# A change to a kernel

A Trainium2 kernel in Tile for eight cores. Each change is traced through the code before it is run; then its result is given, and at the end why.

## The inputs

From the reference program:

~~~python
kernel_name = 'mk_recurrent_d1_jaxref_r2_12dc44'
~~~

The reference program's inputs, by name, type and shape, before any split over the cores:

~~~text
L0_attn_x: bfloat16 [4, 1024, 1024]
L0_attn_qkv_w: bfloat16 [3072, 1024]
L0_attn_qkv_norm_w: bfloat16 [1024]
L0_attn_proj_w: bfloat16 [1024, 1024]
L0_attn_proj_norm_w: bfloat16 [1024]
L0_attn_norm_w: bfloat16 [1024]
L0_attn_s: bfloat16 [16]
L0_ffn_weight: bfloat16 [1024, 1024]
L0_ffn_bias: bfloat16 [1024]
~~~

## The kernel

This version passes the check below. Lines that stand in the diff are not repeated here, as marked.

~~~python
import concourse.bass as bass
from concourse import mybir
from concourse.libnrt import (
    PhysicalAddress,
    get_dma_mask_from_physical,
    logical_to_physical_core_id,
)
from concourse.kernels.custom_comms.operand import DstId, remote_transfer
from concourse.masks import make_identity
F32 = mybir.dt.float32
BF = mybir.dt.bfloat16
U16 = mybir.dt.uint16
ALU = mybir.AluOpType
AF = mybir.ActivationFunctionType
AX = mybir.AxisListType
ET = mybir.EngineType
EPS32 = 1.1920928955078125e-07
NSTEP = 8
def input_shard_spec():
    hg = ("core_b", "hbm")
    return {
        "L0_attn_x": ("core_a", None, None),
        "L0_attn_proj_w": (hg, None),
        "L0_attn_norm_w": (hg,),
        "L0_attn_proj_norm_w": (hg,),
        "L0_attn_s": (hg,),
        "L0_ffn_weight": (hg, None),
        "L0_ffn_bias": (hg,),
    }
def _peers(arm):
    first = arm.logical - arm.logical % 8
    phys = [
        logical_to_physical_core_id(first + r, arm.node_id_4, trn_type="TRN2")
        for r in range(8)
    ]
    return arm.logical % 8, phys
def _split(me, dsts, total):
    per, taken, out = total // len(dsts), 0, []
    for d in dsts:
        free = get_dma_mask_from_physical(me, d) & ~taken
        mine = [e for e in range(16) if free >> e & 1][:per]
        assert len(mine) == per
        m = sum(1 << e for e in mine)
        taken |= m
        out.append(m)
    return out
def kernel(tc, ins, outs):
    with tc.manual_schedule():
        _body(tc, ins, outs)
def _body(tc, ins, outs):
    nc = tc.nc
    x = ins["L0_attn_x"]
    qkv_w = ins["L0_attn_qkv_w"]
    proj_w = ins["L0_attn_proj_w"]
    ffn_w = ins["L0_ffn_weight"]
    out = outs[0]
    V, S, G, T = nc.vector, nc.scalar, nc.gpsimd, nc.tensor
    pools = []
    def pool(**kw):
        p = tc.tile_pool(**kw)
        pools.append(p)
# ... lines 62 to 71 stand in the diff
    psM = pool(name="psM", bufs=2, space=bass.MemoryType.PSUM)
    psS = pool(name="psS", bufs=2, space=bass.MemoryType.PSUM)
# ... lines 74 to 98 stand in the diff
    nc.scalar.dma_start(out=vec[0:8, :], in_=ins["L0_attn_qkv_norm_w"][:].rearrange("(k p) -> k p", p=128))
# ... lines 100 to 105 stand in the diff
    V.memset(onesb[:], 1.0)
    mhalf = sb([128, 4], F32, "mhalf")
    V.memset(mhalf[:], -0.5)
    ident = sb([128, 128], BF, "ident")
    make_identity(nc, ident[:])
    iota_t = sb([128, 128], F32, "iota_t")
    G.iota(iota_t[:], pattern=[[1, 128]], base=0, channel_multiplier=0, allow_small_or_imprecise_dtypes=True)
    diff = sb([128, 128], F32, "diff")
    G.iota(diff[:], pattern=[[1, 128]], base=0, channel_multiplier=-1, allow_small_or_imprecise_dtypes=True)
# ... lines 115 to 137 stand in the diff
            V.bn_stats(out=st[:, i, :], in_=xt[rnd, bb][:, i * 512:(i + 1) * 512])
        mv = small.tile([128, 2], F32, name="mv")
        V.bn_aggr(out=mv[:], in_=st[:])
        a = small.tile([128, 2], F32, name="xa")
        V.tensor_scalar(out=a[:, 0:1], in0=mv[:, 1:2], scalar1=1.0 + EPS32, scalar2=EPS32 * 1e-5, op0=ALU.mult, op1=ALU.add)
        V.tensor_scalar(out=a[:, 1:2], in0=mv[:, 1:2], scalar1=1e-5, scalar2=None, op0=ALU.add)
        ap = small.tile([128, 2], F32, name="xap")
        G.tensor_tensor(out=ap[:], in0=a[:], in1=mhalf[:, 0:2], op=ALU.pow)
        return mv, a, ap
    def ln_apply(rnd, bb, stats):
        mv, a, ap = stats
        h = hpool.tile([128, 1024], BF, name="h")
# ... lines 150 to 160 stand in the diff
        for k in range(8):
# ... lines 162 to 216 stand in the diff
    V.tensor_scalar(out=s_neg[:], in0=cps[:, 0, 0, 0:4], scalar1=-1.0, scalar2=None, op0=ALU.mult)
    sc_neg = sb([128, 2], F32, "sc_neg")
    sv = s_neg[:].rearrange("p (a b) -> p a b", b=2)
    V.tensor_copy(out=sc_neg[0:64, :], in_=sv[0:64, :, 0])
    V.tensor_copy(out=sc_neg[64:128, :], in_=sv[64:128, :, 1])
    lamq = sb([128, 2, 128], BF, "lamq")
    lamT = sb([128, 2], F32, "lamT")
    mask = sb([128, 4, 128], F32, "mask")
    lamr = sb([128, 4], F32, "lamr")
    for h in range(4):
        S.activation(out=mask[:, h, :], in_=diff[:], func=AF.Exp, scale=s_neg[:, h:h + 1])
    for p in range(2):
# ... lines 229 to 286 stand in the diff
        G.memset(t[:], 0.0)
        QB.append(t)
        t = sb([128, 2, 4, 128], BF, "VP%d" % i)
        G.memset(t[:], 0.0)
        VP.append(t)
        t = sb([128, 2, 2, 128], BF, "SB%d" % i)
# ... lines 293 to 359 stand in the diff
        qv = qb[:].rearrange("q p b h t -> q (p b) h t")
        V.tensor_copy(out=qv[0:64, :, 0, :], in_=pv[0:64])
        S.copy(out=qv[64:128, :, 1, :], in_=pv[64:128])
# ... lines 363 to 386 stand in the diff
            for p in range(2):
                T.matmul(ps[:, 2 * p:2 * p + 2, :], lhsT=kt[:, p, bb * 128:(bb + 1) * 128],
                         rhs=qb[:, p, bb, :, :], start=True, stop=True)
            sps.append(ps)
        if not last:
            kps = psT.tile([128, 8, 128], BF, name="psT")
            for bb in range(2):
                for p in range(2):
                    T.transpose(kps[:, bb * 2 + p, :], kt[:, p, bb * 128:(bb + 1) * 128], ident[:])
        st["pr"] = []
        for bb in range(2):
            pm = work.tile([128, 4, 128], BF, name="pm", bufs=3)
            V.tensor_tensor(out=pm[:], in0=sps[bb][:], in1=mask[:], op=ALU.mult)
            st["pr"].append(pm)
        if not last:
            kr = work.tile([128, 2, 4, 64], BF, name="kr")
# ... lines 403 to 419 stand in the diff
        for bb in range(2):
            for p in range(2):
                rhs = bass.AP(vp.tensor, vp[:].offset + bb * 512 + p * 256, [vp[:].ap[0], [192, 2], [1, 64]])
                T.matmul(kvp[:, bb, p, :], lhsT=kr[:, bb, 2 * p:2 * p + 2, :].rearrange("q h d -> q (h d)"),
                         rhs=rhs, start=True, stop=True)
# ... lines 425 to 437 stand in the diff
            sl = slice(64 * hh, 64 * hh + 64)
            kvs = kvp[sl, :, :, 64 * hh:64 * hh + 64]
            if c == 0:
                V.tensor_copy(out=s_new[sl], in_=kvs)
            else:
                V.tensor_tensor(out=s_new[sl], in0=kvs, in1=st["dec"][sl], op=ALU.add)
    def kv_post(c):
        s_new, sb_new = S32[c % 2], SB[c % 2]
        for hh in range(2):
            sl = slice(64 * hh, 64 * hh + 64)
            G.tensor_copy(out=sb_new[sl, :, :, 64 * hh:64 * hh + 64], in_=s_new[sl])
        dec = small.tile([128, 2, 2, 64], F32, name="dec", bufs=2)
        G.tensor_tensor(out=dec[:], in0=s_new[:], in1=lamT[:].unsqueeze(1).unsqueeze(3).to_broadcast([128, 2, 2, 64]),
                        op=ALU.mult)
        st["dec"] = dec
    def stats_mm(c):
        sq = st["sq"]
        sps = psS.tile([128, 2, 2], F32, name="sc")
        for bb in range(2):
            for p in range(2):
                T.matmul(sps[:, bb, :], lhsT=sq[:, p, bb, :], rhs=stw[:, p, :], start=p == 0, stop=p == 1)
        spf = sps[:].rearrange("q b s -> q (b s)")
        ysend = st["ysend"]
# ... lines 461 to 477 stand in the diff
        fs = small.tile([128, 2], F32, name="fs")
        for bb in range(2):
            V.tensor_scalar(out=fs[:, bb:bb + 1], in0=hT[c][bb][:, 1024:1025], scalar1=1.0, scalar2=None, op0=ALU.mult)
            V.scalar_tensor_tensor(out=fs[:, bb:bb + 1], in0=hT[c][bb][:, 1025:1026], scalar=fs[:, bb:bb + 1],
                                   in1=meff[:, 1:2], op0=ALU.add, op1=ALU.mult)
        zf = work.tile([128, 2, 256], F32, name="zf")
# ... lines 484 to 601 stand in the diff
~~~

## The check

Each version is built for the chip and then run in the instruction-level simulator with its race detector on. The run must end, and the outputs must be finite and agree with the reference within bounds. A version can fail by a data race, a semaphore race, a deadlock, NaN or inf, wrong values, a read of memory that it has not written, or a refusal by the build. The simulator fills memory that was never written with NaN and refuses most reads of bytes that still belong to an earlier tile. Tile gives a tile its slot at its first write; tiles of one tag take their slots in the order in which the code first writes them, while other ready work may be reordered; a deadlock over slots is found when the kernel is built.

## Change 1, to the kernel above

~~~diff
--- before.py
+++ after.py
@@ -62,10 +62,11 @@
         return p.__enter__()
     const = pool(name="const", bufs=1)
     wpool = pool(name="wpool", bufs=1)
-    xin = pool(name="xin", bufs=4)
+    xin = pool(name="xin", bufs=1)
     hpool = pool(name="hpool", bufs=2)
     small = pool(name="small", bufs=4)
     zpool = pool(name="zpool", bufs=2)
+    wkeep = pool(name="wkeep", bufs=1)
     wtmp_cm = tc.tile_pool(name="wtmp", bufs=1)
     wtmp = wtmp_cm.__enter__()
     psT = pool(name="psT", bufs=2, space=bass.MemoryType.PSUM)
@@ -74,25 +75,9 @@
     psO = pool(name="psO", bufs=1, space=bass.MemoryType.PSUM)
     def sb(shape, dt=F32, name=None):
         return const.tile(shape, dt, name=name)
-    hg = nc.sync.partition_id() % 4
-    xt = {}
-    def load_x(rnd, bb):
-        t = xin.tile([128, 1024], BF, name="xt")
-        nc.sync.dma_start(out=t[:], in_=x[bb, bass.ds(hg * 128 + rnd * 512, 128), :])
-        xt[rnd, bb] = t
-    wn = [wtmp.tile([128, 2, 1024], BF, name="wn%d" % j) for j in range(5)]
-    def load_qkv(j):
-        nc.sync.dma_start(out=wn[j][:],
-                          in_=qkv_w[bass.ds(hg * 256 + j * 1024, 256), :].rearrange("(a p) d -> p a d", p=128))
-    load_x(0, 0)
-    load_qkv(0)
-    load_qkv(1)
-    load_qkv(2)
-    load_x(0, 1)
-    nc.sync.dma_start(out=wn[3][:], in_=ffn_w[:, :].rearrange("(a p) d -> p a d", p=128))
-    nc.sync.dma_start(out=wn[4][:], in_=proj_w[:, :].rearrange("(a p) d -> p a d", p=128))
-    load_x(1, 0)
-    load_x(1, 1)
+    wn = [(wtmp if j < 3 else wkeep).tile([128, 2, 1024], BF, name="wn%d" % j) for j in range(5)]
+    ffn_v = ffn_w[:, :].rearrange("(a p) d -> p a d", p=128)
+    nc.scalar.dma_start(out=wn[3][:, 0, :], in_=ffn_v[:, 0, :])
     s_row = sb([1, 4], BF, "s_row")
     nc.scalar.dma_start(out=s_row[:], in_=ins["L0_attn_s"][:].unsqueeze(0))
     vec = sb([12, 128], BF, "vec")
@@ -100,6 +85,24 @@
     nc.scalar.dma_start(out=vec[8:10, :], in_=ins["L0_attn_norm_w"][:].rearrange("(k p) -> k p", p=128))
     nc.scalar.dma_start(out=vec[10:12, :], in_=ins["L0_attn_proj_norm_w"][:].rearrange("(k p) -> k p", p=128))
     bias_bc = sb([128, 256], BF, "bias_bc")
+    hg = nc.sync.partition_id() % 4
+    xt = {}
+    def load_x(rnd, bb):
+        t = xin.tile([128, 1024], BF, name="xt%d" % bb)
+        nc.sync.dma_start(out=t[:], in_=x[bb, bass.ds(hg * 128 + rnd * 512, 128), :])
+        xt[rnd, bb] = t
+    def load_qkv(j):
+        nc.sync.dma_start(out=wn[j][:],
+                          in_=qkv_w[bass.ds(hg * 256 + j * 1024, 256), :].rearrange("(a p) d -> p a d", p=128))
+    load_x(0, 0)
+    nc.sync.dma_start(out=wn[3][:, 1, :], in_=ffn_v[:, 1, :])
+    load_qkv(0)
+    load_qkv(1)
+    load_x(0, 1)
+    load_qkv(2)
+    nc.sync.dma_start(out=bias_bc[:], in_=ins["L0_ffn_bias"][:].partition_broadcast(128))
+    bg_v = nc.vector.partition_id() // 4
+    bg_s = nc.scalar.partition_id() // 4
     ones = sb([128, 128], F32, "ones")
     V.memset(ones[:], 1.0)
     onesb = sb([128, 128], BF, "onesb")
@@ -115,23 +118,54 @@
     rev = sb([128, 1], F32, "rev")
     G.iota(rev[:], pattern=[[1, 1]], base=128, channel_multiplier=-1, allow_small_or_imprecise_dtypes=True)
     V.tensor_scalar(out=diff[:], in0=diff[:], scalar1=0.0, scalar2=None, op0=ALU.max)
-    mallA = sb([1, 8, 2], F32, "mallA")
-    mallB = sb([1, 8, 2], F32, "mallB")
+    mall = [sb([1, 8, 2], F32, "mall%d" % i) for i in range(3)]
     hT = [[wpool.tile([128, 1028], BF, name="hT%d_%d" % (c, bb)) for bb in range(2)] for c in range(NSTEP)]
-    yall = [sb([128, 4, 520], BF, "yall%d" % c) for c in range(NSTEP)]
+    LAST = NSTEP - 1
+    yall = [sb([128, 4, 520], BF, "yall%d" % c) for c in range(LAST)]
+    yl = [sb([128, 4, 264], BF, "yl%d" % bb) for bb in range(2)]
     dpool = pool(name="dpool", bufs=1, space=bass.MemoryType.DRAM)
-    obuf = [sb([128, 8, 2, 256], BF, "obuf%d" % c) if c >= NSTEP - 2 else dpool.tile([4, 128, 1024], BF, name="obuf%d" % c)
-            for c in range(NSTEP)]
+    obuf = [dpool.tile([4, 128, 1024], BF, name="obuf%d" % c) for c in range(LAST)]
+    ol = [sb([128, 8, 256], BF, "ol%d" % bb) for bb in range(2)]
     groups = [list(range(8))]
+    nsem = [3, 2 * NSTEP, NSTEP + 1, NSTEP + 1, 3 + 4 + 2 * (NSTEP + 1)]
     col = tc.collective(
-        replica_groups=groups, sems=2 + 4 * NSTEP,
-        shared_outs=[mallA[:], mallB[:]] + [t[:] for h in hT for t in h] + [t[:] for t in yall] + [t[:] for t in obuf])
+        replica_groups=groups, sems=sum(nsem),
+        shared_outs=[t[:] for t in mall] + [t[:] for h in hT for t in h] + [t[:] for t in yall + yl + obuf + ol])
     cc = col.__enter__()
-    sems = list(cc.sems)
-    sem_a, sem_b = sems[0:2]
-    sem_h = [sems[2 + 2 * c:4 + 2 * c] for c in range(NSTEP)]
-    sem_y = sems[2 + 2 * NSTEP:2 + 3 * NSTEP]
-    sem_o = sems[2 + 3 * NSTEP:]
+    free_sems = list(cc.sems)
+    def take(n):
+        r = free_sems[:n]
+        del free_sems[:n]
+        return r
+    sem_m = take(3)
+    sem_h = [take(2) for c in range(NSTEP)]
+    sem_y = take(NSTEP + 1)
+    sem_o = take(NSTEP + 1)
+    unsettled = {}
+    def sent(key, slot, n, src):
+        unsettled[key] = (slot, n, src)
+    def settle(key):
+        if key in unsettled:
+            slot, n, src = unsettled.pop(key)
+            cc.wait_inc(slot, n, acquire_for_writing=[src], block_collective=True)
+    def mean_send(i, src):
+        (slot,) = take(1)
+        inc = cc.remote_dma_broadcast_einops(mall[i][:], src, remote_sem=sem_m[i], repeat="R p f -> S p R f", local_sem=slot)
+        sent(("m", i), slot, nc.gpsimd.remote_dma_broadcast_local_sem_inc, src)
+        cc.wait_inc(sem_m[i], inc, acquire=[mall[i][:]])
+    def group_send(key, src, dst_of, sem_of):
+        (slot,) = take(1)
+        for arm in tc.SwitchCoreId([ET.Pool], n=256):
+            r, phys = _peers(arm)
+            me, g0 = phys[r], r - r % 4
+            dsts = phys[g0:g0 + 4]
+            tr = []
+            for d, m in zip(dsts, _split(me, dsts, 16)):
+                pa = PhysicalAddress.from_phys(d)
+                tr.append(remote_transfer(dst_ids=[DstId(rid=pa.rid, pnc=pa.pnc)], dma_engine_mask=m,
+                                          remote_sem=sem_of(r % 4).sem, src=src, dst=dst_of(r % 4)))
+            cc.remote_dma_fused(tr, local_sem=slot)
+        sent(key, slot, 16, src)
     def ln_stats(rnd, bb):
         st = small.tile([128, 2, 6], F32, name="st")
         for i in range(2):
@@ -150,11 +184,11 @@
         V.tensor_scalar(out=h[:], in0=xt[rnd, bb][:], scalar1=mv[:, 0:1], scalar2=ap[:, 0:1],
                         op0=ALU.subtract, op1=ALU.mult)
         hs = hpool.tile([128, 1028], BF, name="hsend")
-        ic = small.tile([128, 1], F32, name="xic")
-        V.tensor_scalar(out=ic[:], in0=ap[:, 1:2], scalar1=a[:, 0:1], scalar2=ap[:, 0:1], op0=ALU.mult, op1=ALU.mult)
-        V.tensor_copy(out=hs[:, 1024:1025], in_=ic[:])
-        V.tensor_tensor(out=hs[:, 1025:1026], in0=ic[:], in1=hs[:, 1024:1025], op=ALU.subtract)
-        G.memset(hs[:, 1026:1028], 0.0)
+        ic = small.tile([128, 2], F32, name="xic")
+        V.tensor_scalar(out=ic[:, 0:1], in0=ap[:, 1:2], scalar1=a[:, 0:1], scalar2=ap[:, 0:1], op0=ALU.mult, op1=ALU.mult)
+        V.tensor_copy(out=hs[:, 1024:1025], in_=ic[:, 0:1])
+        V.tensor_tensor(out=hs[:, 1025:1026], in0=ic[:, 0:1], in1=hs[:, 1024:1025], op=ALU.subtract)
+        V.memset(hs[:, 1026:1028], 0.0)
         return h, hs
     def h_transpose(h):
         ps = psT.tile([128, 8, 128], BF, name="psT")
@@ -162,55 +196,59 @@
             T.transpose(ps[:, k, :], h[:, k * 128:(k + 1) * 128], ident[:])
         return ps
     def send_h(rnd, bb, hs):
-        for arm in tc.SwitchCoreId([ET.Pool], n=256):
-            r, phys = _peers(arm)
-            me, g0 = phys[r], r - r % 4
-            dsts = phys[g0:g0 + 4]
-            c = r % 4 + 4 * rnd
-            tr = []
-            for d, m in zip(dsts, _split(me, dsts, 16)):
-                pa = PhysicalAddress.from_phys(d)
-                tr.append(remote_transfer(dst_ids=[DstId(rid=pa.rid, pnc=pa.pnc)], dma_engine_mask=m,
-                                          remote_sem=sem_h[c][bb].sem, src=hs[:], dst=hT[c][bb][:]))
-            cc.remote_dma_fused(tr)
+        group_send(("h", rnd, bb), hs[:], lambda g: hT[g + 4 * rnd][bb][:], lambda g: sem_h[g + 4 * rnd][bb])
         for g in range(4):
             cc.wait_inc(sem_h[g + 4 * rnd][bb], 4, acquire=[hT[g + 4 * rnd][bb][:]])
-    wT = [wpool.tile([128, 8, 256], BF, name="wT%d" % j) for j in range(5)]
+    wq = wpool.tile([128, 8, 256], BF, name="wq")
+    wkv = wpool.tile([128, 8, 512], BF, name="wkv")
+    wf = wpool.tile([128, 8, 256], BF, name="wf")
+    wp = wpool.tile([128, 8, 256], BF, name="wp")
+    wT = [wq[:], wkv[:, :, 0:256], wkv[:, :, 256:512], wf[:], wp[:]]
     wabs = {}
     def w_and(j):
-        t = wtmp.tile([128, 2048], BF, name="wabs", bufs=2)
-        V.tensor_scalar(out=t[:].bitcast(U16), in0=wn[j][:].rearrange("p a d -> p (a d)").bitcast(U16),
+        t = wkeep.tile([128, 1024], BF, name="wabs", bufs=2)
+        V.tensor_scalar(out=t[:].bitcast(U16), in0=wn[j][:, bass.ds(bg_v, 1), :].rearrange("p a d -> p (a d)").bitcast(U16),
                         scalar1=0x7FFF, scalar2=None, op0=ALU.bitwise_and)
         wabs[j] = t
     def w_sum(j, dst, first, last):
-        for i in range(16):
+        for i in range(8):
             T.matmul(dst, lhsT=wabs[j][:, i * 128:(i + 1) * 128], rhs=onesb[:, 0:1],
-                     start=first and i == 0, stop=last and i == 15)
+                     start=first and i == 0, stop=last and i == 7)
     def w_tr(j, a):
         ps = psT.tile([128, 8, 128], BF, name="psT")
         for k in range(8):
             T.transpose(ps[:, k, :], wn[j][:, a, k * 128:(k + 1) * 128], ident[:])
         return ps
     def w_ev(j, a, ps, eng):
+        dst = wT[j][:, :, a * 128:(a + 1) * 128]
         if eng is S:
-            S.copy(out=wT[j][:, :, a * 128:(a + 1) * 128], in_=ps[:])
+            S.copy(out=dst, in_=ps[:])
         else:
-            V.tensor_copy(out=wT[j][:, :, a * 128:(a + 1) * 128], in_=ps[:])
-    def w_q1(j, inv, eng):
-        z = zpool.tile([128, 8, 256], BF, name="z")
-        if eng is S:
-            S.activation(out=z[:], in_=wT[j][:], func=AF.Copy, scale=inv, bias=192.0)
-        else:
-            V.tensor_scalar(out=z[:], in0=wT[j][:], scalar1=inv, scalar2=192.0, op0=ALU.mult, op1=ALU.add)
-        return z
-    def w_q2(j, z, nw):
-        V.tensor_scalar(out=z[:], in0=z[:], scalar1=-192.0, scalar2=-1.0, op0=ALU.add, op1=ALU.max)
-        if nw is None:
-            V.tensor_scalar(out=wT[j][:], in0=z[:], scalar1=1.0, scalar2=None, op0=ALU.min)
-        else:
-            for k in range(8):
-                V.tensor_scalar(out=wT[j][:, k, :], in0=z[:, k, :], scalar1=1.0, scalar2=nw[:, k:k + 1],
-                                op0=ALU.min, op1=ALU.mult)
+            V.tensor_copy(out=dst, in_=ps[:])
+    def z_act(z, w, inv):
+        S.activation(out=z, in_=w, func=AF.Copy, scale=inv, bias=192.0)
+    def z_dve(z, w, inv):
+        V.tensor_scalar(out=z, in0=w, scalar1=inv, scalar2=192.0, op0=ALU.mult, op1=ALU.add)
+    def z_low(z):
+        V.tensor_scalar(out=z, in0=z, scalar1=-192.0, scalar2=-1.0, op0=ALU.add, op1=ALU.max)
+    def z_high(w, z):
+        V.tensor_scalar(out=w, in0=z, scalar1=1.0, scalar2=None, op0=ALU.min)
+    def z_high_nw(w, z, nw):
+        for k in range(8):
+            V.tensor_scalar(out=w[:, k, :], in0=z[:, k, :], scalar1=1.0, scalar2=nw[:, k:k + 1], op0=ALU.min, op1=ALU.mult)
+    def new_z():
+        return zpool.tile([128, 8, 512], BF, name="z")
+    def mean_in2(i):
+        ps = psS.tile([128, 16], F32, name="sc")
+        T.matmul(ps[:], lhsT=ones[0:1, :], rhs=mall[i][:].rearrange("p r f -> p (r f)"), start=True, stop=True)
+        tot = sb([128, 2], F32, "tot%d" % i)
+        V.tensor_reduce(out=tot[:], in_=ps[:].rearrange("p (r f) -> p f r", f=2), axis=AX.X, op=ALU.add)
+        return tot
+    def mean_in(i, lo):
+        T.matmul(pacc[:, lo:lo + 16], lhsT=ones[0:1, :], rhs=mall[i][:].rearrange("p r f -> p (r f)"), start=True, stop=True)
+        tot = sb([128, 2], F32, "tot%d" % i)
+        V.tensor_reduce(out=tot[:], in_=pacc[:, lo:lo + 16].rearrange("p (r f) -> p f r", f=2), axis=AX.X, op=ALU.add)
+        return tot
     cps = psO.tile([128, 2, 2, 128], F32, name="ops")
     T.matmul(cps[:, 0, 0, 0:4], lhsT=onesb[0:1, :], rhs=s_row[:], start=True, stop=True)
     s_neg = sb([128, 4], F32, "s_neg")
@@ -229,58 +267,79 @@
         S.activation(out=lamq[:, p, :], in_=iota_t[:], func=AF.Exp, scale=sc_neg[:, p:p + 1])
     S.activation(out=lamT[:], in_=sc_neg[:], func=AF.Exp, scale=128.0)
     S.activation(out=lamr[:], in_=s_neg[:], func=AF.Exp, scale=rev[:, 0:1])
+    pacc = psO.tile([128, 512], F32, name="kvps")
+    meff = sb([128, 3], F32, "meff")
+    minv = sb([128, 3], F32, "minv")
+    msend = [sb([1, 2], F32, "msend%d" % i) for i in range(3)]
+    part = sb([128, 4], F32, "part")
+    for t in msend:
+        V.memset(t[:], 0.0)
+    f0 = w_tr(3, 0)
+    w_ev(3, 0, f0, V)
     st00 = ln_stats(0, 0)
-    w_and(0)
-    pacc = psO.tile([128, 512], F32, name="kvps")
-    q0 = w_tr(0, 0)
-    q1 = w_tr(0, 1)
-    w_sum(0, pacc[:, 0:1], True, False)
-    w_ev(0, 0, q0, V)
+    f1 = w_tr(3, 1)
+    w_ev(3, 1, f1, S)
+    w_and(3)
+    w_sum(3, pacc[:, 1:2], True, True)
     h00, hs00 = ln_apply(0, 0, st00)
+    V.tensor_copy(out=part[:, 1:2], in_=pacc[:, 1:2])
     hp = h_transpose(h00)
-    w_ev(0, 1, q1, V)
+    T.matmul(cps[0:1, 0, 1, 1:2], lhsT=part[:, 1:2], rhs=ones[:, 0:1], start=True, stop=True)
+    V.tensor_copy(out=msend[1][:, 0:1], in_=cps[0:1, 0, 1, 1:2])
+    mean_send(1, msend[1][:])
     V.tensor_copy(out=hs00[:, 0:1024], in_=hp[:].rearrange("p k t -> p (k t)"))
     send_h(0, 0, hs00)
-    G.affine_select(out=mask[:], in_=mask[:], pattern=[[0, 4], [1, 128]], compare_op=ALU.is_ge,
-                    fill=0.0, base=0, channel_multiplier=-1)
-    wsumK = sb([128, 1], F32, "wsumK")
-    wjunk = zpool.tile([128, 8, 256], BF, name="z")
-    S.activation(out=wjunk[:].rearrange("p k f -> p (k f)"), in_=wn[1][:].rearrange("p a d -> p (a d)"), func=AF.Abs,
-                 accum_out=wsumK[:])
-    k0 = w_tr(1, 0)
-    w_ev(1, 0, k0, S)
-    w_and(2)
-    w_sum(2, pacc[:, 0:1], False, True)
-    part = sb([128, 2], F32, "part")
+    wsumQ = sb([128, 1], F32, "wsumQ")
+    wjunk = zpool.tile([128, 8, 512], BF, name="z")
+    S.activation(out=wjunk[:, 0:2, :].rearrange("p k f -> p (k f)"),
+                 in_=wn[0][:, bass.ds(bg_s, 1), :].rearrange("p a d -> p (a d)"), func=AF.Abs, accum_out=wsumQ[:])
+    q0 = w_tr(0, 0)
+    w_ev(0, 0, q0, S)
+    w_and(1)
+    w_sum(1, pacc[:, 0:1], True, True)
     V.tensor_copy(out=part[:, 0:1], in_=pacc[:, 0:1])
-    T.matmul(cps[0:1, 0, 1, 0:1], lhsT=part[:, 0:1], rhs=ones[:, 0:1], start=True, stop=False)
-    T.matmul(cps[0:1, 0, 1, 0:1], lhsT=wsumK[:], rhs=ones[:, 0:1], start=False, stop=True)
-    msA = sb([1, 2], F32, "msA")
-    V.memset(msA[:], 0.0)
-    V.tensor_copy(out=msA[:, 0:1], in_=cps[0:1, 0, 1, 0:1])
-    inc = cc.remote_dma_broadcast_einops(mallA[:], msA[:], remote_sem=sem_a, repeat="R p f -> S p R f")
-    cc.wait_inc(sem_a, inc, acquire=[mallA[:]])
     vps = psS.tile([128, 12], BF, name="sc")
     T.transpose(vps[:], vec[:], ident[0:12, 0:12])
     vcol = sb([128, 12], F32, "vcol")
     V.tensor_copy(out=vcol[:], in_=vps[:])
     nwq32, nwo32 = vcol[:, 0:8], vcol[:, 8:10]
-    stw = sb([128, 2, 2], BF, "stw")
-    V.memset(stw[:], 1.0)
-    V.tensor_tensor(out=stw[:, :, 1], in0=nwo32, in1=nwo32, op=ALU.mult)
-    nwy = sb([128, 2], F32, "nwy")
-    V.tensor_tensor(out=nwy[:], in0=nwo32, in1=vcol[:, 10:12], op=ALU.mult)
     st01 = ln_stats(0, 1)
-    k1 = w_tr(1, 1)
-    w_ev(1, 1, k1, S)
-    v0 = w_tr(2, 0)
-    w_ev(2, 0, v0, V)
-    v1 = w_tr(2, 1)
-    w_ev(2, 1, v1, S)
+    totF = mean_in(1, 32)
+    V.tensor_scalar(out=meff[:, 1:2], in0=totF[:, 0:1], scalar1=1.0 / (1024 * 1024), scalar2=None, op0=ALU.mult)
+    V.tensor_scalar(out=minv[:, 1:2], in0=meff[:, 1:2], scalar1=1e-10, scalar2=None, op0=ALU.add)
+    V.reciprocal(out=minv[:, 1:2], in_=minv[:, 1:2])
+    z = new_z()
+    zf_ = z[:, :, 0:256]
+    z_dve(zf_, wf[:], minv[:, 1:2])
+    z_low(zf_)
+    z_high(wf[:], zf_)
+    w_and(2)
+    w_sum(2, pacc[:, 3:4], True, True)
     h01, hs01 = ln_apply(0, 1, st01)
     hp = h_transpose(h01)
+    V.tensor_copy(out=part[:, 3:4], in_=pacc[:, 3:4])
+    T.matmul(cps[0:1, 0, 1, 0:1], lhsT=part[:, 0:1], rhs=ones[:, 0:1], start=True, stop=False)
+    T.matmul(cps[0:1, 0, 1, 0:1], lhsT=wsumQ[:], rhs=ones[:, 0:1], start=False, stop=False)
+    T.matmul(cps[0:1, 0, 1, 0:1], lhsT=part[:, 3:4], rhs=ones[:, 0:1], start=False, stop=True)
+    V.tensor_copy(out=msend[0][:, 0:1], in_=cps[0:1, 0, 1, 0:1])
+    mean_send(0, msend[0][:])
     V.tensor_copy(out=hs01[:, 0:1024], in_=hp[:].rearrange("p k t -> p (k t)"))
     send_h(0, 1, hs01)
+    q1 = w_tr(0, 1)
+    w_ev(0, 1, q1, S)
+    for j in (1, 2):
+        for a in range(2):
+            ps = w_tr(j, a)
+            w_ev(j, a, ps, S)
+    load_x(1, 1)
+    nc.sync.dma_start(out=wn[4][:], in_=proj_w[:, :].rearrange("(a p) d -> p a d", p=128))
+    load_x(1, 0)
+    xs = wpool.tile([128, 2, NSTEP, 256], BF, name="xs")
+    for bb in range(2):
+        nc.sync.dma_start(out=xs[:, bb, :, :],
+                          in_=x[bb].rearrange("(c p) d -> p c d", p=128)[:, :, bass.ds(hg * 256, 256)])
+    G.affine_select(out=mask[:], in_=mask[:], pattern=[[0, 4], [1, 128]], compare_op=ALU.is_ge,
+                    fill=0.0, base=0, channel_multiplier=-1)
     QB, VP, SB = [], [], []
     for i in range(2):
         t = sb([128, 2, 2, 2, 128], BF, "QB%d" % i)
@@ -293,67 +352,22 @@
         G.memset(t[:], 0.0)
         SB.append(t)
     S32 = [sb([128, 2, 2, 64], F32, "S32_%d" % i) for i in range(2)]
-    f0 = w_tr(3, 0)
-    w_ev(3, 0, f0, S)
-    f1 = w_tr(3, 1)
-    w_ev(3, 1, f1, S)
-    meff = sb([128, 3], F32, "meff")
-    minv = sb([128, 3], F32, "minv")
-    T.matmul(pacc[:, 16:32], lhsT=ones[0:1, :], rhs=mallA[:].rearrange("p r f -> p (r f)"), start=True, stop=True)
-    totA = sb([128, 2], F32, "totA")
-    V.tensor_reduce(out=totA[:], in_=pacc[:, 16:32].rearrange("p (r f) -> p f r", f=2), axis=AX.X, op=ALU.add)
-    V.tensor_scalar(out=meff[:, 0:1], in0=totA[:, 0:1], scalar1=0.5 / (3072 * 1024), scalar2=1e-5, op0=ALU.mult, op1=ALU.max)
-    V.reciprocal(out=minv[:, 0:1], in_=meff[:, 0:1])
-    z = w_q1(0, minv[:, 0:1], V)
-    zk = w_q1(1, minv[:, 0:1], S)
-    w_q2(0, z, nwq32)
-    zv = w_q1(2, minv[:, 0:1], S)
-    w_q2(1, zk, nwq32)
-    nc.scalar.dma_start(out=bias_bc[:], in_=ins["L0_ffn_bias"][:].partition_broadcast(128))
-    xs = wpool.tile([128, 2, NSTEP, 256], BF, name="xs")
-    for bb in range(2):
-        nc.sync.dma_start(out=xs[:, bb, :, :],
-                          in_=x[bb].rearrange("(c p) d -> p c d", p=128)[:, :, bass.ds(hg * 256, 256)])
+    stw = sb([128, 2, 2], BF, "stw")
+    G.memset(stw[:], 1.0)
+    G.tensor_tensor(out=stw[:, :, 1], in0=nwo32, in1=nwo32, op=ALU.mult)
+    nwy = sb([128, 2], F32, "nwy")
+    G.tensor_tensor(out=nwy[:], in0=nwo32, in1=vcol[:, 10:12], op=ALU.mult)
     cst = sb([128, 4], F32, "cst")
-    def startup_fp():
-        w_and(3)
-        w_sum(3, pacc[:, 1:2], True, True)
-        w_and(4)
-        w_sum(4, pacc[:, 2:3], True, True)
-        partB = sb([128, 2], F32, "partB")
-        V.tensor_copy(out=partB[:], in_=pacc[:, 1:3])
-        T.matmul(cps[0:1, 0, 1, 4:6], lhsT=ones[:, 0:1], rhs=partB[:], start=True, stop=True)
-        msB = sb([1, 2], F32, "msB")
-        V.tensor_copy(out=msB[:], in_=cps[0:1, 0, 1, 4:6])
-        inc = cc.remote_dma_broadcast_einops(mallB[:], msB[:], remote_sem=sem_b, repeat="R p f -> S p R f")
-        cc.wait_inc(sem_b, inc, acquire=[mallB[:]])
-    def startup_fp2():
-        T.matmul(pacc[:, 32:48], lhsT=ones[0:1, :], rhs=mallB[:].rearrange("p r f -> p (r f)"), start=True, stop=True)
-        tot = sb([128, 2], F32, "totB")
-        V.tensor_reduce(out=tot[:], in_=pacc[:, 32:48].rearrange("p (r f) -> p f r", f=2), axis=AX.X, op=ALU.add)
-        V.tensor_scalar(out=meff[:, 1:2], in0=tot[:, 0:1], scalar1=0.5 / (1024 * 1024), scalar2=None, op0=ALU.mult)
-        V.tensor_scalar(out=meff[:, 2:3], in0=tot[:, 1:2], scalar1=0.5 / (1024 * 1024), scalar2=1e-5, op0=ALU.mult, op1=ALU.max)
-        md = sb([128, 2], F32, "md")
-        V.tensor_scalar(out=md[:, 0:1], in0=meff[:, 1:2], scalar1=1e-10, scalar2=None, op0=ALU.add)
-        V.tensor_copy(out=md[:, 1:2], in_=meff[:, 2:3])
-        V.reciprocal(out=minv[:, 1:3], in_=md[:])
-    def startup_cst():
-        m3 = sb([128, 1], F32, "m3")
-        V.tensor_scalar(out=m3[:], in0=meff[:, 0:1], scalar1=meff[:, 0:1], scalar2=meff[:, 0:1], op0=ALU.mult, op1=ALU.mult)
-        V.tensor_scalar(out=cst[:, 0:1], in0=m3[:], scalar1=m3[:, 0:1], scalar2=1.0 / (64 * 1024), op0=ALU.mult, op1=ALU.mult)
-        V.tensor_scalar(out=cst[:, 1:2], in0=m3[:], scalar1=meff[:, 2:3], scalar2=0.125, op0=ALU.mult, op1=ALU.mult)
-        V.tensor_scalar(out=cst[:, 2:3], in0=cst[:, 0:1], scalar1=EPS32, scalar2=None, op0=ALU.mult)
     st = {}
     def htv(c, bb, k):
         return hT[c][bb][:, k * 128:(k + 1) * 128]
-    def qk_mm(c, j):
-        ps = psM.tile([128, 2, 256], F32, name="mm")
+    def new_mm():
+        return psM.tile([128, 2, 256], F32, name="mm")
+    def qk_mm(c, j, ps, bb):
         for p in range(2):
-            for bb in range(2):
-                for k in range(8):
-                    T.matmul(ps[:, p, bb * 128:(bb + 1) * 128], lhsT=wT[j][:, k, p * 128:(p + 1) * 128],
-                             rhs=htv(c, bb, k), start=k == 0, stop=k == 7)
-        return ps
+            for k in range(8):
+                T.matmul(ps[:, p, bb * 128:(bb + 1) * 128], lhsT=wT[j][:, k, p * 128:(p + 1) * 128],
+                         rhs=htv(c, bb, k), start=k == 0, stop=k == 7)
     def q_ev(c, ps):
         qb = QB[c % 2]
         pv = ps[:].rearrange("q p (b t) -> q (p b) t", b=2)
@@ -363,24 +377,21 @@
         ql = work.tile([128, 2, 2, 128], BF, name="ql")
         V.tensor_tensor(out=ql[:], in0=ps[:].rearrange("q p (b t) -> q p b t", b=2),
                         in1=lamq[:].unsqueeze(2).to_broadcast([128, 2, 2, 128]), op=ALU.mult)
-        st["ql"] = ql
+        st["ql", c] = ql
     def k_ev(c, ps):
         kt = work.tile([128, 2, 256], BF, name="kt")
         S.copy(out=kt[:], in_=ps[:])
-        st["kt"] = kt
-    def tok_mm(c, j):
-        ps = psM.tile([128, 2, 256], F32, name="mm")
-        for bb in range(2):
-            for k in range(8):
-                T.matmul(ps[:, bb, :], lhsT=htv(c, bb, k), rhs=wT[j][:, k, :], start=k == 0, stop=k == 7)
-        return ps
+        st["kt", c] = kt
+    def tok_mm(c, j, ps, bb):
+        for k in range(8):
+            T.matmul(ps[:, bb, :], lhsT=htv(c, bb, k), rhs=wT[j][:, k, :], start=k == 0, stop=k == 7)
     def v_ev(c, ps):
         vp = VP[c % 2]
         vv = bass.AP(vp.tensor, vp[:].offset, [vp[:].ap[0], [256, 4], [192, 2], [1, 64]])
         S.copy(out=vv, in_=ps[:].rearrange("q b (p h e) -> q (b p) h e", p=2, h=2))
     def scores(c):
         last = c == NSTEP - 1
-        qb, kt = QB[c % 2], st["kt"]
+        qb, kt = QB[c % 2], st["kt", c]
         sps = []
         for bb in range(2):
             ps = psS.tile([128, 4, 128], F32, name="sc")
@@ -403,17 +414,18 @@
             V.tensor_tensor(out=kr[:], in0=kps[:, 0:4, :].rearrange("q (b p) (h d) -> q b (p h) d", b=2, h=2),
                             in1=lamr[:].unsqueeze(1).unsqueeze(3).to_broadcast([128, 2, 4, 64]), op=ALU.mult)
             st["kr"] = kr
-    def ops_mm(c):
-        pr, vp, ql, sbd = st["pr"], VP[c % 2], st["ql"], SB[(c + 1) % 2]
-        ops = psO.tile([128, 2, 2, 128], F32, name="ops")
-        for p in range(2):
-            for bb in range(2):
+    def ops_mm(c, bbs=(0, 1)):
+        pr, vp, ql, sbd = st["pr"], VP[c % 2], st["ql", c], SB[(c + 1) % 2]
+        if 0 in bbs:
+            st["ops"] = psO.tile([128, 2, 2, 128], F32, name="ops")
+        ops = st["ops"]
+        for bb in bbs:
+            for p in range(2):
                 for h in range(2):
                     T.matmul(ops[:, p, bb, :], lhsT=vp[:, bb, 2 * p + h, :], rhs=pr[bb][:, 2 * p + h, :],
                              start=h == 0, stop=(h == 1 and c == 0))
                 if c > 0:
                     T.matmul(ops[:, p, bb, :], lhsT=sbd[:, bb, p, :], rhs=ql[:, p, bb, :], start=False, stop=True)
-        st["ops"] = ops
     def kv_mm(c):
         vp, kr = VP[c % 2], st["kr"]
         kvp = psO.tile([128, 2, 2, 128], F32, name="kvps")
@@ -425,13 +437,32 @@
         st["kvp"] = kvp
     def y_scale(c):
         ops = st["ops"]
-        ysend = work.tile([128, 520], BF, name="ysend", bufs=3)
+        ysend = work.tile([128, 520], BF, name="ysend", bufs=4)
         sq = work.tile([128, 2, 2, 128], BF, name="sq")
         S.activation(out=sq[:], in_=ops[:], func=AF.Square)
         for p in range(2):
             V.tensor_scalar(out=ysend[:, p * 256:(p + 1) * 256], in0=ops[:, p, :, :].rearrange("q b t -> q (b t)"),
                             scalar1=nwy[:, p:p + 1], scalar2=None, op0=ALU.mult)
         st["ysend"], st["sq"] = ysend, sq
+    def y_scale_last(bb):
+        ops = st["ops"]
+        ysend = work.tile([128, 264], BF, name="ysl", bufs=2)
+        sq = work.tile([128, 2, 128], BF, name="sql", bufs=2)
+        S.activation(out=sq[:], in_=ops[:, :, bb, :], func=AF.Square)
+        for p in range(2):
+            V.tensor_scalar(out=ysend[:, p * 128:(p + 1) * 128], in0=ops[:, p, bb, :],
+                            scalar1=nwy[:, p:p + 1], scalar2=None, op0=ALU.mult)
+        return ysend, sq
+    def stats_last(bb, ysend, sq):
+        sps = psS.tile([128, 2], F32, name="sc")
+        for p in range(2):
+            T.matmul(sps[:], lhsT=sq[:, p, :], rhs=stw[:, p, :], start=p == 0, stop=p == 1)
+        V.tensor_copy(out=ysend[:, 256:258], in_=sps[:])
+        V.tensor_tensor(out=ysend[:, 258:260], in0=sps[:], in1=ysend[:, 256:258], op=ALU.subtract)
+        V.memset(ysend[:, 260:264], 0.0)
+        i = LAST + bb
+        group_send(("y", i), ysend[:], lambda g: yl[bb][:, g, :], lambda g: sem_y[i])
+        cc.wait_inc(sem_y[i], 16, acquire=[yl[bb][:]])
     def kv_add(c):
         s_new, kvp = S32[c % 2], st["kvp"]
         for hh in range(2):
@@ -461,17 +492,8 @@
         V.tensor_copy(out=ysend[:, 512:516], in_=spf)
         V.tensor_tensor(out=ysend[:, 516:520], in0=spf, in1=ysend[:, 512:516], op=ALU.subtract)
     def send_y(c):
-        ysend = st["ysend"]
-        for arm in tc.SwitchCoreId([ET.Pool], n=256):
-            r, phys = _peers(arm)
-            me, g0 = phys[r], r - r % 4
-            dsts = phys[g0:g0 + 4]
-            tr = []
-            for d, m in zip(dsts, _split(me, dsts, 16)):
-                pa = PhysicalAddress.from_phys(d)
-                tr.append(remote_transfer(dst_ids=[DstId(rid=pa.rid, pnc=pa.pnc)], dma_engine_mask=m,
-                                          remote_sem=sem_y[c].sem, src=ysend[:], dst=yall[c][:, r % 4, :]))
-            cc.remote_dma_fused(tr)
+        settle(("y", c - 2))
+        group_send(("y", c), st["ysend"][:], lambda g: yall[c][:, g, :], lambda g: sem_y[c])
         cc.wait_inc(sem_y[c], 16, acquire=[yall[c][:]])
     gs = {}
     def ffn_ev(c, ps):
@@ -484,118 +506,215 @@
         for bb in range(2):
             V.scalar_tensor_tensor(out=zf[:, bb, :], in0=ps[:, bb, :], scalar=fs[:, bb:bb + 1], in1=bias_bc[:],
                                    op0=ALU.mult, op1=ALU.add)
-        g = work.tile([128, 2, 256], BF, name="g", bufs=3)
+        g = work.tile([128, 2, 256], BF, name="g", bufs=6)
         S.activation(out=g[:], in_=zf[:], func=AF.Silu)
         gs[c] = g
-    def rr_chain(c):
-        ya = yall[c]
-        ss = small.tile([128, 4], F32, name="ss")
-        V.tensor_reduce(out=ss[:], in_=ya[:, :, 512:520].rearrange("q g (l f) -> q f g l", l=2), axis=AX.XY, op=ALU.add)
+    def rr_chain(c, ya, lo, nb):
+        ss = small.tile([128, 2 * nb], F32, name="ss%d" % nb)
+        V.tensor_reduce(out=ss[:], in_=ya[:, :, lo:lo + 4 * nb].rearrange("q g (l f) -> q f g l", l=2), axis=AX.XY, op=ALU.add)
         sv_ = ss[:].rearrange("q (b s) -> q b s", s=2)
-        r1 = small.tile([128, 2], F32, name="r1")
+        r1 = small.tile([128, nb], F32, name="r1%d" % nb)
         V.tensor_scalar(out=r1[:], in0=sv_[:, :, 0], scalar1=cst[:, 2:3], scalar2=1e-6 * EPS32, op0=ALU.mult, op1=ALU.add)
-        r2 = small.tile([128, 2], F32, name="r2")
+        r2 = small.tile([128, nb], F32, name="r2%d" % nb)
         V.scalar_tensor_tensor(out=r2[:], in0=sv_[:, :, 1], scalar=cst[:, 0:1], in1=r1[:], op0=ALU.mult, op1=ALU.add)
-        G.tensor_tensor(out=r2[:], in0=r2[:], in1=mhalf[:, 0:2], op=ALU.pow)
-        rr = small.tile([128, 2], F32, name="rr")
-        G.tensor_tensor(out=rr[:], in0=r2[:], in1=cst[:, 1:2].to_broadcast([128, 2]), op=ALU.mult)
-        st["rr"] = rr
+        G.tensor_tensor(out=r2[:], in0=r2[:], in1=mhalf[:, 0:nb], op=ALU.pow)
+        rr = small.tile([128, nb], F32, name="rr%d" % nb)
+        G.tensor_tensor(out=rr[:], in0=r2[:], in1=cst[:, 1:2].to_broadcast([128, nb]), op=ALU.mult)
+        return rr
     def proj_mm(c, bb, ps):
         ya = yall[c]
         for j in range(8):
             o = (j % 2) * 256 + bb * 128
             T.matmul(ps[:, bb, :], lhsT=ya[:, j // 2, o:o + 128], rhs=wT[4][:, j, :], start=j == 0, stop=j == 7)
-    def proj_ev(c, ps):
-        rr, g = st["rr"], gs[c]
+    def proj_ev(c, ps, rr):
+        g = gs[c]
         tmp = work.tile([128, 2, 256], BF, name="tmp")
         for bb in range(2):
             V.scalar_tensor_tensor(out=tmp[:, bb, :], in0=ps[:, bb, :], scalar=rr[:, bb:bb + 1], in1=g[:, bb, :],
                                    op0=ALU.mult, op1=ALU.mult)
-        ob = work.tile([128, 2, 256], BF, name="ob", bufs=3)
+        ob = work.tile([128, 2, 256], BF, name="ob", bufs=4)
         V.tensor_tensor(out=ob[:], in0=tmp[:], in1=xs[:, :, c, :], op=ALU.add)
         return ob
     def send_o(c, ob):
-        staged = c >= NSTEP - 2
+        settle(("o", c - 2))
+        (slot,) = take(1)
         for arm in tc.SwitchCoreId([ET.Pool, ET.SP], n=256):
             r, phys = _peers(arm)
             pa = PhysicalAddress.from_phys(phys[0])
             (m,) = _split(phys[r], [phys[0]], 8)
-            if staged:
-                src, dst = ob[:].rearrange("p b f -> p (b f)"), obuf[c][:, r, :, :].rearrange("p b f -> p (b f)")
-            else:
-                g0 = (r % 4) * 256
-                src, dst = ob[:], obuf[c][2 * (r // 4):2 * (r // 4) + 2, :, g0:g0 + 256].rearrange("b p f -> p b f")
+            g0 = (r % 4) * 256
             cc.remote_dma_fused([remote_transfer(
-                dst_ids=[DstId(rid=pa.rid, pnc=pa.pnc)], dma_engine_mask=m, remote_sem=sem_o[c].sem, src=src, dst=dst)])
+                dst_ids=[DstId(rid=pa.rid, pnc=pa.pnc)], dma_engine_mask=m, remote_sem=sem_o[c].sem, src=ob[:],
+                dst=obuf[c][2 * (r // 4):2 * (r // 4) + 2, :, g0:g0 + 256].rearrange("b p f -> p b f"))], local_sem=slot)
             if r == 0:
                 cc.wait_inc(sem_o[c], 64, acquire=[obuf[c][:]])
-                if not staged:
-                    nc.sync.dma_start(out=out[:, c * 128:(c + 1) * 128, :], in_=obuf[c][:])
-                    continue
+                nc.sync.dma_start(out=out[:, c * 128:(c + 1) * 128, :], in_=obuf[c][:])
+        sent(("o", c), slot, 8, ob[:])
+    def out_last(bb):
+        c = LAST
+        rr = rr_chain(c, yl[bb], 256, 1)
+        ps = new_mm()
+        for j in range(8):
+            o = (j % 2) * 128
+            T.matmul(ps[:, 0, :], lhsT=yl[bb][:, j // 2, o:o + 128], rhs=wT[4][:, j, :], start=j == 0, stop=j == 7)
+        tmp = work.tile([128, 256], BF, name="tmpl")
+        V.scalar_tensor_tensor(out=tmp[:], in0=ps[:, 0, :], scalar=rr[:, 0:1], in1=gs[c][:, bb, :], op0=ALU.mult, op1=ALU.mult)
+        ob = work.tile([128, 256], BF, name="obl")
+        V.tensor_tensor(out=ob[:], in0=tmp[:], in1=xs[:, bb, c, :], op=ALU.add)
+        (slot,) = take(1)
+        i = LAST + bb
+        for arm in tc.SwitchCoreId([ET.Pool, ET.SP], n=256):
+            r, phys = _peers(arm)
+            pa = PhysicalAddress.from_phys(phys[0])
+            (m,) = _split(phys[r], [phys[0]], 8)
+            cc.remote_dma_fused([remote_transfer(
+                dst_ids=[DstId(rid=pa.rid, pnc=pa.pnc)], dma_engine_mask=m, remote_sem=sem_o[i].sem, src=ob[:],
+                dst=ol[bb][:, r, :])], local_sem=slot)
+            if r == 0:
+                cc.wait_inc(sem_o[i], 64, acquire=[ol[bb][:]])
                 for bg in range(2):
-                    for bb in range(2):
-                        nc.sync.dma_start(
-                            out=out[2 * bg + bb, c * 128:(c + 1) * 128, :].rearrange("p (h f) -> p h f", h=4),
-                            in_=obuf[c][:, 4 * bg:4 * bg + 4, bb, :])
-    work = None
-    p0 = w_tr(4, 0)
-    p1 = w_tr(4, 1)
-    w_ev(4, 0, p0, S)
-    w_ev(4, 1, p1, S)
-    startup_fp()
-    w_q2(2, zv, nwq32)
+                    nc.sync.dma_start(
+                        out=out[2 * bg + bb, c * 128:(c + 1) * 128, :].rearrange("p (h f) -> p h f", h=4),
+                        in_=ol[bb][:, 4 * bg:4 * bg + 4, :])
+        sent(("o", i), slot, 8, ob[:])
+    def proj_sum():
+        p0 = w_tr(4, 0)
+        p1 = w_tr(4, 1)
+        w_ev(4, 0, p0, S)
+        w_ev(4, 1, p1, S)
+        w_and(4)
+        w_sum(4, pacc[:, 2:3], True, True)
+        V.tensor_copy(out=part[:, 2:3], in_=pacc[:, 2:3])
+        T.matmul(cps[0:1, 0, 1, 2:3], lhsT=part[:, 2:3], rhs=ones[:, 0:1], start=True, stop=True)
+        V.tensor_copy(out=msend[2][:, 0:1], in_=cps[0:1, 0, 1, 2:3])
+        mean_send(2, msend[2][:])
+    def proj_quant():
+        tot = mean_in2(2)
+        V.tensor_scalar(out=meff[:, 2:3], in0=tot[:, 0:1], scalar1=1.0 / (1024 * 1024), scalar2=1e-5, op0=ALU.mult, op1=ALU.max)
+        V.reciprocal(out=minv[:, 2:3], in_=meff[:, 2:3])
+        zp = new_z()
+        z_act(zp[:, :, 0:256], wp[:], minv[:, 2:3])
+        z_low(zp[:, :, 0:256])
+        z_high(wp[:], zp[:, :, 0:256])
+        m3 = sb([128, 1], F32, "m3")
+        V.tensor_scalar(out=m3[:], in0=meff[:, 0:1], scalar1=meff[:, 0:1], scalar2=meff[:, 0:1], op0=ALU.mult, op1=ALU.mult)
+        V.tensor_scalar(out=cst[:, 0:1], in0=m3[:], scalar1=m3[:, 0:1], scalar2=1.0 / (64 * 1024), op0=ALU.mult, op1=ALU.mult)
+        V.tensor_scalar(out=cst[:, 1:2], in0=m3[:], scalar1=meff[:, 2:3], scalar2=0.125, op0=ALU.mult, op1=ALU.mult)
+        V.tensor_scalar(out=cst[:, 2:3], in0=cst[:, 0:1], scalar1=EPS32, scalar2=None, op0=ALU.mult)
+    early = 4
+    psf = {}
+    for c in range(early):
+        psf[c] = new_mm() if c < 2 else psS.tile([128, 2, 256], F32, name="sc")
+        tok_mm(c, 3, psf[c], 0)
+    for c in range(early):
+        tok_mm(c, 3, psf[c], 1)
+    totA = mean_in(0, 16)
+    V.tensor_scalar(out=meff[:, 0:1], in0=totA[:, 0:1], scalar1=1.0 / (3072 * 1024), scalar2=1e-5, op0=ALU.mult, op1=ALU.max)
+    V.reciprocal(out=minv[:, 0:1], in_=meff[:, 0:1])
+    z = new_z()
+    z_dve(z[:, :, 0:256], wq[:], minv[:, 0:1])
+    zkv = new_z()
+    z_act(zkv[:, :, 0:256], wT[1], minv[:, 0:1])
+    z_act(zkv[:, :, 256:512], wT[2], minv[:, 0:1])
+    z_low(z[:, :, 0:256])
+    z_high_nw(wq[:], z[:, :, 0:256], nwq32)
     wtmp_cm.__exit__(None, None, None)
     work = pool(name="work", bufs=2, reuse_waits="tile")
+    ffn_ev(0, psf[0])
+    z_low(zkv[:])
+    z_high_nw(wkv[:], zkv[:], nwq32)
+    ffn_ev(1, psf[1])
+    ps = new_mm()
+    qk_mm(0, 0, ps, 0)
+    qk_mm(0, 0, ps, 1)
     for c in range(NSTEP):
-        psq = qk_mm(c, 0)
-        q_ev(c, psq)
-        psk = qk_mm(c, 1)
-        k_ev(c, psk)
-        psv = tok_mm(c, 2)
-        v_ev(c, psv)
+        last = c == LAST
+        if c == 0:
+            q_ev(0, ps)
+        ps = new_mm()
+        qk_mm(c, 1, ps, 0)
+        qk_mm(c, 1, ps, 1)
+        k_ev(c, ps)
+        ps = new_mm()
+        tok_mm(c, 2, ps, 0)
+        tok_mm(c, 2, ps, 1)
+        v_ev(c, ps)
+        if c == 0:
+            ffn_ev(2, psf[2])
+            ffn_ev(3, psf[3])
         scores(c)
         if c == 0:
-            startup_fp2()
-            zf_ = w_q1(3, minv[:, 1:2], S)
-            w_q2(3, zf_, None)
-            zp_ = w_q1(4, minv[:, 2:3], S)
-            w_q2(4, zp_, None)
-            startup_cst()
-        psf = tok_mm(c, 3)
-        ffn_ev(c, psf)
-        if c in (1, 2):
-            stx = ln_stats(1, c - 1)
+            proj_sum()
+        if c == 0:
+            psq = new_mm()
+            qk_mm(1, 0, psq, 0)
+            qk_mm(1, 0, psq, 1)
+        elif last:
+            rr = rr_chain(c - 1, yall[c - 1], 512, 2)
+            psp = new_mm()
+            proj_mm(c - 1, 0, psp)
+            proj_mm(c - 1, 1, psp)
+        elif c < early:
+            rr = rr_chain(c - 1, yall[c - 1], 512, 2)
+            psp = new_mm()
+            proj_mm(c - 1, 0, psp)
+            proj_mm(c - 1, 1, psp)
+        else:
+            psf[c] = new_mm()
+            tok_mm(c, 3, psf[c], 0)
+            tok_mm(c, 3, psf[c], 1)
+            ffn_ev(c, psf[c])
+            rr = rr_chain(c - 1, yall[c - 1], 512, 2)
+        if last:
+            ops_mm(c, (0,))
+            y0 = y_scale_last(0)
+            ops_mm(c, (1,))
+            y1 = y_scale_last(1)
+            ob = proj_ev(c - 1, psp, rr)
+            psf[c] = new_mm()
+            tok_mm(c, 3, psf[c], 0)
+            stats_last(0, *y0)
+            stats_last(1, *y1)
+            send_o(c - 1, ob)
+            tok_mm(c, 3, psf[c], 1)
+            ffn_ev(c, psf[c])
+            out_last(0)
+            out_last(1)
+            break
+        ops_mm(c)
+        kv_mm(c)
+        y_scale(c)
+        kv_add(c)
         if c > 0:
-            rr_chain(c - 1)
-        ops_mm(c)
-        if c < NSTEP - 1:
-            kv_mm(c)
-        y_scale(c)
-        if c < NSTEP - 1:
-            kv_add(c)
-        if c > 0:
-            psp = psM.tile([128, 2, 256], F32, name="mm")
-            proj_mm(c - 1, 0, psp)
+            psq = new_mm()
+            qk_mm(c + 1, 0, psq, 0)
         stats_mm(c)
         send_y(c)
         if c > 0:
+            qk_mm(c + 1, 0, psq, 1)
+        if c >= early:
+            psp = new_mm()
+            proj_mm(c - 1, 0, psp)
             proj_mm(c - 1, 1, psp)
-            ob = proj_ev(c - 1, psp)
-        if c < NSTEP - 1:
-            kv_post(c)
+        kv_post(c)
+        if c > 0:
+            ob = proj_ev(c - 1, psp, rr)
+        q_ev(c + 1, psq)
         if c > 0:
             send_o(c - 1, ob)
+        if c == 0:
+            settle(("h", 0, 0))
+            settle(("h", 0, 1))
+            proj_quant()
         if c in (1, 2):
-            h, hs = ln_apply(1, c - 1, stx)
+            h, hs = ln_apply(1, 2 - c, stx)
             hp = h_transpose(h)
             S.copy(out=hs[:, 0:1024], in_=hp[:].rearrange("p k t -> p (k t)"))
-            send_h(1, c - 1, hs)
-    c = NSTEP - 1
-    rr_chain(c)
-    psp = psM.tile([128, 2, 256], F32, name="mm")
-    proj_mm(c, 0, psp)
-    proj_mm(c, 1, psp)
-    send_o(c, proj_ev(c, psp))
+            send_h(1, 2 - c, hs)
+        if c in (0, 1):
+            stx = ln_stats(1, 1 - c)
+    for key in list(unsettled):
+        settle(key)
     col.__exit__(None, None, None)
     for p in reversed(pools):
         p.__exit__(None, None, None)
~~~

### Trace

**Step 1. Hunks in order.**
- Pools: `xin` goes to `bufs=1` with tags `xt0`/`xt1`, and `wkeep` is new.
- Loads: `wn[3]`, `wn[4]` and `wabs` move to `wkeep`. `wn[3]` arrives in halves from two queues, `bias_bc` comes from sync, and `bg_v`, `bg_s` are new.
- Shared buffers: `mall` ×3, `yall` ×7, `yl`, `ol`, `obuf` ×7 in DRAM. The semaphore list is regrouped, with `sent`/`settle`, `mean_send` and `group_send`.
- Weights: `wq`, `wkv`, `wf`, `wp`; sums use one half of each tile; `z` is doubled.
- Startup: ffn comes first, three means are sent separately, and setup moves to G.
- Per-`bb` matmul helpers, `ql`/`kt` keyed by step, and `*_last` functions.
- Main loop: four early ffn products, the next q computed one step ahead, a split last step.

**Step 2. SBUF space, in bytes per partition.**
- `const`: `yall` 29120, `yl` 4224, `ol` 8192, QB+VP+SB+S32 12288, the rest about 5900; near 59700.
- `wpool`: hT 33280, weights 20480, `xs` 8192 = 61952.
- `xin` 4096, `hpool` 8256, `small` about 4100, `zpool` 16384, `wkeep` 8192+4096.
- `work`: about 36000 with `g` ×6, `ob` ×4, `ysend` ×4.

The total is near 202800. The Trainium skill's SBUF page leaves about 208 KiB (212992). It fits with roughly 10 KB spare. PSUM: psT 2, psM 2, psS 2, psO 2 tags = 8 banks, and `[128,2,256]` F32 in `psS` is exactly 2 KiB.

**Step 3. Semaphore supply.** `nsem` = 3+16+9+9+25 = 62. Slots taken: means 3; h sends 4; y sends 7 from `send_y` plus 2 from `stats_last`; o sends 7 plus 2. That is 25, so `take(1)` never runs empty. Each slot serves one send. Local counts: four destinations × 4 engines = 16, matching `sent(key, slot, 16, src)`; `_split(..., 8)` to one destination gives 8, as recorded. Remote counts: four senders × 4 = 16 on `sem_y[i]`, and eight × 8 = 64 on `sem_o[i]`. Last-step indices are 7 and 8 in lists of nine.

**Step 4. Can a send source be rewritten early?**
- `hsend` has 2 slots. The third, round 1 at c=1, follows `settle(("h", 0, 0))` and `(0, 1)` at the end of c=0.
- `ysend` has 4 slots. `ysend(4)` reuses slot 0, settled in `send_y(2)`; `ysend(6)` reuses slot 2, settled in `send_y(4)`.
- `ob` has 4. `ob(4)` at c=5 needs `o0`, settled by `send_o(2)` at c=3; `ob(6)` needs `o2`, settled by `send_o(4)` at c=5.
- `ysl` and `obl` have two slots for two uses. `msend` tiles are not written after their send.

Everything else is settled before `col.__exit__`.

**Step 5. Do the half sums still give full means?** Cores r and r+4 hold the same weight rows. `bass.ds(bg_v, 1)` picks half 0 on cores 0–3 and half 1 on 4–7, and 1024 elements give eight 128-wide matmuls. The scale moves from 0.5 to 1.0, which agrees. Q goes through `wsumQ` with `bg_s`, K through `part[:, 0:1]`, V through `part[:, 3:4]`; all three enter one consecutive start/stop group. `wjunk[:, 0:2, :]` is 1024 elements, matching its input. `msend` is zeroed before column 0 is filled, so `mall` holds no unwritten column.

**Step 6. Accumulation bits in `pacc` and `cps`.** Every start clears its bank × quadrant bits. `pacc` groups are cols 1, 0, 32:48, 3, 16:32, 2; each ends before the next starts in PE order, and cleared bits leave data in place. The three-matmul group on `cps[0:1, 0, 1, 0:1]` has no other matmul between. `ops_mm` puts h=0, h=1 and the state product together for each (bb, p). `tok_mm` with bb=1 starts after bb=0 has finished in that bank. No partial sum is lost.

**Step 7. PSUM slots: is there a cycle?** `psf[0..1]` fill psM and `psf[2..3]` fill psS. `mean_in(0, 16)` uses `pacc`, not psS, so it does not need a held slot. `ffn_ev(0)` and `(1)` precede the q0 tile and k tile. `ffn_ev(2)` and `(3)` precede `scores(0)`.
- c=0: q0 A, k B, v A, psq B.
- c=1: k A, v B, psp A, psq B; proj_ev and q_ev free both.
- c=4: k A, v B, psf A, psq B, psp A after `ffn_ev(4)`.
- c=7: k A, v B, psp A, psf B; `out_last(0)` takes A after `proj_ev`, `out_last(1)` B after `ffn_ev(7)`.

`pacc` and `cps` last appear in `proj_sum`, before `ops_mm(0)` and `kv_mm(0)`; `proj_quant` uses psS through `mean_in2`. No cycle appears.

**Step 8. Other rotating tiles.** z: `wjunk`, ffn, q, kv, proj, each slot's previous user consumed earlier in the code. `z_low(zkv[:])` reads both halves, each written by a `z_act`. `wabs` order 3, 1, 2, 4 with two slots: each sum precedes the reuse. `xt1` for round 1 is loaded after `ln_apply(0, 1)`. `g` has six slots: 0–3 early, `g(6)` reuses `g(0)`, read at c=1. `ql(c+1)` is written after `ops_mm(c)`; `QB[(c+1)%2]` was last read by `scores(c-1)`.

**Step 9. Pairing of round 1.** c=0 takes `ln_stats(1, 1)`; c=1 applies `(1, 2-1)` = (1, 1), then stats (1, 0); c=2 applies (1, 0). `qk_mm(4, ...)` first needs round 1 at the end of c=3, after both sends.

**Step 10. Do engine orders stall across cores?** V reaches the `totF` reduce, which needs Pool past `mean_send(1)`; that needs only work earlier on each core. `hs00` is written by V before `totF`, so `send_h(0, 0)` is not held behind it. `mean_send(0)` precedes the wait for `totA`. In the last step both `stats_last` sends precede `send_o(6)`, and `rr_chain(6)` needs only `sem_y[6]`. Each send stands before its wait on every core.

**Step 11. Definitions and operands.** `cst` and the quantised `wp` are made in `proj_quant` at c=0, before `rr_chain(0)` at c=1. `wf` and `meff[:, 1:2]` precede the early `tok_mm`/`ffn_ev`. `work` opens before its first tile. The G operations moved here touch only SBUF (`stw`, `nwy`, `vcol`), so the PSUM bar does not bite. `rr_chain` with nb=1 reads 256:260, giving two sums; `stats_last` writes 256:264 fully. In the last step S and V read `ops` while PE writes the other bb in the same bank; the PSUM page calls such overlap a collision, but Tile orders same-bank accesses of two engines on one tile.

**Step 12. Weighing.** No fault follows from the printed lines. What stays open is the builder's handling of `local_sem` and `acquire_for_writing`, whose inside is not printed. The riskiest new access is the reuse of `ysend`/`ob`/`hsend` slots under remote reads, closed by `cc.wait_inc(slot, n, acquire_for_writing=[src], block_collective=True)` placed before each reuse. The forecast is a pass.

Verdict before the run: it passes the check (chance of passing: 82 in 100).

### Result

The version passed the check.

## Why change 1 passed

A near version deadlocked:

~~~text
concourse.bass_interp.DeadlockException: Deadlock detected!
Tile hsend_2387 (needed by I-2390, InstTensorCopy from kernel.py::189) is waiting for a slot of tag 'hsend' (without tag= or offset=, a tile's tag is its name) of pool 'hpool' (bufs=2); all of that tag's slots are held by hsend_295, hsend_636.
If the tiles on a line above must be live at the same time, raise bufs= for their tag or give some of them another tag.
Core 0, ins I-2391, InstTensorTensor from kernel.py::190 deadlocked waiting for instruction I-2390, InstTensorCopy from kernel.py::189 to complete in instruction I-2391
[cut]
~~~

From that version to this one:

~~~diff
--- before.py
+++ after.py
@@ -297,5 +297,6 @@
     w_ev(0, 0, q0, S)
     w_and(1)
-    w_sum(1, pacc[:, 0:1], True, False)
+    w_sum(1, pacc[:, 0:1], True, True)
+    V.tensor_copy(out=part[:, 0:1], in_=pacc[:, 0:1])
     vps = psS.tile([128, 12], BF, name="sc")
     T.transpose(vps[:], vec[:], ident[0:12, 0:12])
@@ -314,10 +315,11 @@
     z_high(wf[:], zf_)
     w_and(2)
-    w_sum(2, pacc[:, 0:1], False, True)
+    w_sum(2, pacc[:, 3:4], True, True)
     h01, hs01 = ln_apply(0, 1, st01)
     hp = h_transpose(h01)
-    V.tensor_copy(out=part[:, 0:1], in_=pacc[:, 0:1])
+    V.tensor_copy(out=part[:, 3:4], in_=pacc[:, 3:4])
     T.matmul(cps[0:1, 0, 1, 0:1], lhsT=part[:, 0:1], rhs=ones[:, 0:1], start=True, stop=False)
-    T.matmul(cps[0:1, 0, 1, 0:1], lhsT=wsumQ[:], rhs=ones[:, 0:1], start=False, stop=True)
+    T.matmul(cps[0:1, 0, 1, 0:1], lhsT=wsumQ[:], rhs=ones[:, 0:1], start=False, stop=False)
+    T.matmul(cps[0:1, 0, 1, 0:1], lhsT=part[:, 3:4], rhs=ones[:, 0:1], start=False, stop=True)
     V.tensor_copy(out=msend[0][:, 0:1], in_=cps[0:1, 0, 1, 0:1])
     mean_send(0, msend[0][:])
@@ -702,4 +704,6 @@
             send_o(c - 1, ob)
         if c == 0:
+            settle(("h", 0, 0))
+            settle(("h", 0, 1))
             proj_quant()
         if c in (1, 2):
~~~

The tightest place is the tag `hsend`: `hpool` has `bufs=2`, and four tiles of that tag are written. The first two, for (0, 0) and (0, 1), are sent before the main loop. The third is written at c=1 by `ln_apply(1, 2 - c, stx)`, the fourth at c=2.

`group_send` issues the send and records it in `unsettled`, but declares no wait on its local count. The wait on its local count is declared by `settle`, whose `acquire_for_writing=[src]` names the old tile once more. The lines `settle(("h", 0, 0))` and `settle(("h", 0, 1))` place it at the end of c=0, before the third tile's first write. With `block_collective=True` each is a Pool wait that ends once 16 has arrived, and both slots can then be released.

The other lines that differ regroup the K and V sums and touch no `hsend` tile. The near version lacks the two `settle` lines, so the waits are left to `for key in list(unsettled)` after the loop. The message names I-2390, the tensor copy that first writes a new `hsend`, waiting while hsend_295 and hsend_636 hold both slots. Only `ln_apply` makes tiles of this tag, so these are the first two, held for the settles that the code writes after the loop. The deciding rule comes from the code and the message: under `manual_schedule`, when no other slot of the tag comes free, a tile's last use must not stand on its engine behind work that waits for the tile that needs its slot. Such a deadlock, found while building, gives no program.

On a chip. No chip run of this version is shown, and a pass in the simulator leaves that open.

The trace in hindsight. The forecast was right. Step 4 decided it: it counted two `hsend` slots, put the third tile at c=1 and found both settles at the end of c=0. It asked only about early rewriting; the near run shows that without these lines the slot is never freed. Recounted: 62 semaphores with 25 single-use slots, `ysend`, `ob` and `g` reuse, the psM rotation, and the bytes near 202800. The doubt in step 12 about `acquire_for_writing` is settled for this simulator. The space estimate in step 2 is rounded in its smaller parts.

To carry over. When a change defers the wait on a send's local count, check for each source tag that the declared wait is written before the first write of the tile that takes its slot, not only before the kernel's end.
